# A change to a kernel

A Trainium2 kernel in raw Bass. Each change is traced through the code before it is run; then its result is given, and at the end why.

## The inputs

From the reference program:

~~~python
kernel_name = 'mk_gnn_ffn_d2_gnn_r16_b7a4e7'
~~~

The reference program's inputs, by name, type and shape:

~~~text
x: float32 [6250, 256]
src: int32 [100000]
dst: int32 [100000]
edge_attr_64: float32 [100000, 64]
L0_gnn_W_fc: float32 [256, 256]
L0_gnn_W_e: float32 [64, 256]
L0_gnn_attn_h: float32 [8, 32]
L0_gnn_attn_e: float32 [8, 32]
L0_gnn_attn_t: float32 [8, 32]
L0_gnn_bias: float32 [8, 32]
L0_ffn_sW1: float32 [256, 256]
L0_ffn_sb1: float32 [256]
L0_ffn_sW2: float32 [256, 128]
L0_ffn_sb2: float32 [128]
L0_ffn_sW3: float32 [128, 256]
L0_ffn_sb3: float32 [256]
L0_ffn_eW1: float32 [4, 256, 128]
L0_ffn_eb1: float32 [4, 128]
L0_ffn_eW2: float32 [4, 128, 64]
L0_ffn_eb2: float32 [4, 64]
L0_ffn_eW3: float32 [4, 64, 256]
L0_ffn_eb3: float32 [4, 256]
L0_ffn_gW: float32 [256, 4]
L0_ffn_gb: float32 [4]
L1_gnn_W_src: float32 [256, 256]
L1_gnn_gamma: float32 [256]
L1_gnn_beta: float32 [256]
L1_ffn_router_w: float32 [32, 256]
L1_ffn_router_b: float32 [32]
L1_ffn_W1: float32 [32, 256, 64]
L1_ffn_b1: float32 [32, 64]
L1_ffn_W2: float32 [32, 64, 256]
L1_ffn_b2: float32 [32, 256]
~~~

## The kernel

This version passes the check below. Parts that the changes do not touch are left out, as marked.

~~~python
from contextlib import ExitStack, contextmanager
import concourse.bass as bass
from concourse import mybir
fp32 = mybir.dt.float32
bf16 = mybir.dt.bfloat16
i32 = mybir.dt.int32
u32 = mybir.dt.uint32
ALU = mybir.AluOpType
ACT = mybir.ActivationFunctionType
AX = mybir.AxisListType
P = 125
N, E, D = 6250, 100000, 256
NT = N // P
ES = E // P
KD = D // 128
H0, HD = 8, 32
DE = 64
NG, SH1, SH2, EH1, EH2 = 4, 256, 128, 128, 64
NE, EH = 32, 64
HB = NE * EH // 128
NR = N + P
QB = 100
UT = 16
EPS = 1e-5
SLOPE = 0.2
LOW = -1.0e30
SKIP = 4000000
GT = 2
GC = GT * P
ds = bass.ds
# ... lines 31 to 44 stand in the diff
    def dram(name, shape, dt=fp32):
        return nc.dram_tensor(name, shape, dt, kind="Internal").ap()
    FT = dram("ft_rows", (N, D + H0))
    ETD = dram("et_rows", (N, H0))
    STARTD = dram("et_at_starts", (E, H0))
    PRED = dram("score_parts", (E, H0))
    CONTD = dram("edge_goes_on", (E,))
    RANKD = dram("edge_rank", (E,))
    RSUMD = dram("sums_by_rank", (N, D))
    XND = dram("normed_rows", (N, D))
    with ctx:
        def sb(stack, name, shape, dt=fp32):
            return stack.enter_context(nc.sbuf_tensor(name, shape, dt))
# ... lines 58 to 60 left out
        def sem(name):
            current[-1][1].append(current[-1][0].enter_context(nc.semaphore(name)))
            return current[-1][1][-1]
        def gather_sem(name):
            return ctx.enter_context(nc.semaphore(name))
        @contextmanager
        def phase():
            with ExitStack() as stack:
                current.append((stack, []))
                yield
                with nc.Block() as block:
                    @block.sync
                    def _(sp):
                        for one in current[-1][1]:
                            sp.sem_clear(one)
                current.pop()
        def sems(name, n):
            return [sem(f"{name}{k}") for k in range(n)]
        sem.gather = lambda name, n=1: [gather_sem(f"{name}{k}") for k in range(n)]
        pace = {e: ctx.enter_context(nc.semaphore(f"pace_{e}")) for e in ("pe", "act", "dve", "pool", "sp")}
# ... lines 81 to 83 left out
        iota = sb(ctx, "iota", [128, 128])
# ... lines 85 to 91 left out
        SRCT = sb(ctx, "SRCT", [P, ES], i32)
        RELT = sb(ctx, "RELT", [P, ES])
        BASEI = sb(ctx, "BASEI", [1, ES], i32)
# ... lines 95 to 103 left out
        with phase(), ExitStack() as s:
            ACC = sb(s, "ACC0", [128, KD * NR])
            attend(nc, sb, ps, sem, sems, pace, FT, PRED, CONTD, ident, iota, SRCT, RELT, BASEI, ACC)
            rank_rows(nc, sb, ps, sem, sems, pace, "a", ident, None, ACC, RSUMD)
        X = sb(ctx, "X", [P, NT * D])
# ... lines 109 to 113 left out
        with phase(), ExitStack() as s:
            norm_stats(nc, sb, sem, "c", X, MEAN, RSTD, epsc)
            store_normed(nc, sb, sem, sems, pace, X, MEAN, RSTD, XND)
            ACC = sb(s, "ACC1", [128, KD * NR])
# ... lines 118 to 161 left out
            def _(act):
                act.wait_ge(stats_done, 1)
                nc.scalar.activation(SD[:, :], MV[:, :, 1], ACT.Sqrt, bias=epsc[0:P, :]).then_inc(sd_done, 1)
# ... lines 165 to 207 left out
            def _(dve):
                with dve.Fori(0, NT // GT) as g:
                    for k in range(GT):
                        hold(dve, xn_free[k], g + 1, pace["dve"])
                        i = g * GT + k
                        nc.vector.tensor_scalar(xn[k][:, :], X[:, ds(i * D, D)], MEAN[:, ds(i, 1)],
                                                RSTD[:, ds(i, 1)], ALU.subtract, ALU.mult).then_inc(xn_ready[k], 1)
# ... lines 215 to 260 left out
def prepare_edges(nc, sb, ps, sem, sems, pace, src, dst, edge_attr, W_e, attn_e, ident, iota, below,
                  ETD, STARTD, PRED, CONTD, RANKD, DEG, RDEG, FIRSTI, RANKI, SRCT, RELT, BASEI):
    C = 16
    NCH = ES // C
    with ExitStack() as s:
# ... lines 266 to 270 left out
        with ExitStack() as t:
# ... lines 272 to 282 left out
            pQ = ps(t, "pQ", [128, 512])
# ... lines 284 to 332 left out
                def _(pe):
                    pe.wait_ge(prep, 2)
                    for b in range(ES // QB):
                        if b:
                            pe.wait_ge(qc, b)
                        nc.tensor.transpose(pQ[0:P, 0:QB], QF[:, b, :], ident[0:QB, 0:QB]).then_inc(qt, 1)
# ... lines 339 to 341 left out
            hot, hot_free = sems("hot", 2), sems("hot_free", 2)
# ... lines 343 to 345 left out
                def _(sp):
                    with sp.Fori(0, NCH // 2) as g:
                        for k in range(2):
                            hold(sp, e_free[k], g + 1, pace["sp"])
                            j = (g * 2 + k) * (C * DE)
                            sp.dma_start(ebuf[k][:, :], ev[:, ds(j, C * DE)]).then_inc(e_in[k], 16)
# ... lines 352 to 431 left out
                def _(pe):
                    pe.wait_ge(tot, 1)
                    for n in range(2):
                        last = nc.tensor.matmul(pQ[0:P, n:n + 1], below[0:P, 0:P], TOT[:, n:n + 1], start=True, stop=True)
                    last.then_inc(pre, 1)
# ... lines 437 to 461 left out
        with ExitStack() as t:
# ... lines 463 to 478 left out
            with nc.Block() as block:
                @block.gpsimd
                def _(pool):
                    pool.indirect_dma_start(C0[:, :], None, ETD[:, :],
                                            bass.IndirectOffsetOnAxis(ap=DXI[:, 1:2], axis=0)).then_inc(c0_in, 16)
# ... lines 484 to 507 left out
                def _(dve):
                    nc.vector.tensor_tensor(CONT[:, :], DX[:, 1:ES + 1], DX[:, 0:ES], ALU.is_equal).then_inc(c_done, 1)
# ... lines 510 to 517 left out
                    nc.vector.tensor_scalar(OFF[:, :], pR[0][0:P, 0:1], 1.0, None, ALU.subtract)
                    dve.drain()
                    nc.vector.tensor_scalar(RK[:, :], RK[:, :], OFF[:, :], None, ALU.add).then_inc(rk_done, 1)
                    dve.wait_ge(in_, 16)
                    dve.wait_ge(c0_in, 16)
                    for h in range(H0):
                        nc.vector.tensor_tensor_scan(head(F, h), CONT[:, :], head(F, h), C0[:, h:h + 1], ALU.mult, ALU.add)
                    dve.drain()
                    nc.vector.tensor_tensor(V[:, :], V[:, :], F[:, :], ALU.add).then_inc(v_done, 1)
                    dve.wait_ge(rq_in, 32)
                    nc.vector.tensor_copy(BASEI[:, :], BASEF[:, :])
                    nc.vector.tensor_copy(OFFQ[:, :], RQ[:, :, 0])
                    dve.drain()
                    for b in range(ES // QB):
                        last = nc.vector.tensor_scalar(RQ[:, b, :], RQ[:, b, :], OFFQ[:, b:b + 1], None, ALU.subtract)
                    last.then_inc(rq_done, 1)
                    for b in range(ES // QB):
                        dve.wait_ge(rt, b + 1)
# ... lines 536 to 547 stand in the diff
        CT = sb(s, "CTU", [128, P + 1])
        PEN = sb(s, "PENU", [128, P + 1])
        U = {n: sb(s, f"U_{n}", [128, P]) for n in ("f", "b", "m", "ex", "fs", "bs", "a", "first", "rest")}
        WHOLE = sb(s, "WHOLE", [128, NCH])
        ATT = sb(s, "ATT", [P, H0, UT])
        HSEL = sb(s, "HSEL", [128, H0])
        MSEL = sb(s, "MSEL", [128, UT])
        HSELT = sb(s, "HSELT", [H0, 128])
        FSEL = sb(s, "FSEL", [H0, KD, 128])
        Q = sb(s, "Qends", [128, 6, UT])
        QS = sb(s, "QS", [H0, 6, UT])
# ... lines 559 to 569 stand in the diff
        NBK = 4
        pA = [ps(s, f"apA{m}", [128, 512]) for m in range(NBK)]
        MQ, SQ, FQ, GQ, CQ, WQ = range(6)
        ld, sel, sel2 = sem("parts_in"), sem("sel_set"), sem("sel_T")
# ... lines 574 to 584 stand in the diff
                    nc.gpsimd.memset(one[:, :], 1.0).then_inc(sel, 1)
                nc.gpsimd.memset(FSEL[:, :, :], 1.0).then_inc(sel, 1)
                pool.wait_ge(sel, 3)
                n = 3
                for one, pat, base, mul in ((HSEL, [[-UT, H0]], 0, 1), (HSEL, [[UT, H0]], UT - 1, -1),
                                            (HSELT, [[1, 128]], 0, -UT), (HSELT, [[-1, 128]], UT - 1, UT)):
                    nc.gpsimd.affine_select(out=one[:, :], in_=one[:, :], compare_op=ALU.is_ge, fill=0.0,
# ... lines 592 to 594 left out
                for sign, base in ((1, 0), (-1, HD - 1)):
                    nc.gpsimd.affine_select(out=FSEL[:, :, :], in_=FSEL[:, :, :], compare_op=ALU.is_ge, fill=0.0, base=base,
                                            pattern=[[128 * sign, KD], [sign, 128]], channel_multiplier=-HD * sign).then_inc(sel, 1)
                    n += 1
                    pool.wait_ge(sel, n)
                nc.gpsimd.iota(BU[:, :], pattern=[[-1, UT]], base=0, channel_multiplier=1,
                               allow_small_or_imprecise_dtypes=True).then_inc(sel2, 1)
            @block.vector
            def _(dve):
                nc.vector.memset(CONTU[:, NCH * P:NCH * P + 1], 0.0)
# ... lines 605 to 610 stand in the diff
                dve.drain()
# ... lines 612 to 645 stand in the diff
                    nc.scalar.activation(PEN[:, :], CONTU[:, ds(c * P, P + 1)], ACT.Identity, bias=LOWC[:, :],
                                         scale=-LOW).then_inc(pen_ready, 1)
                def exponentials(c):
                    hold(act, v_ready, c + 1, pace["act"])
                    nc.scalar.activation(U["ex"][:, :], U["m"][:, :], ACT.Exp).then_inc(x_ready, 1)
                def chain(c):
                    hold(act, xa_ready, c + 1, pace["act"])
                    nc.scalar.activation(XA[:, :, :], XA[:, :, :], ACT.Exp).then_inc(xe_ready, 1)
                def attention(c):
# ... lines 655 to 685 stand in the diff
                    hold(pe, e_ready, c + 1, pace["pe"])
                    nc.tensor.transpose(pU[:, 0:P], SC[:, :, :].rearrange("p h m -> p (h m)"),
                                        ident[0:P, 0:P]).then_inc(u_ready, 1)
                def ends(c):
                    hold(pe, q_ready, c + 1, pace["pe"])
                    nc.tensor.matmul(pQ[0:H0, 0:6 * UT], HSEL[:, :], Q[:, :, :].rearrange("p q m -> p (q m)"),
                                     start=True, stop=True).then_inc(qs_ready, 1)
# ... lines 693 to 717 stand in the diff
                                                    HOT[k][:, m, :], start=True, stop=True)
# ... lines 719 to 822 stand in the diff
        G = [[sb(s, f"G{tag}{k}_{m}", [P, D]) for m in range(K)] for k in range(2)]
        HOT = [sb(s, f"HOT{tag}{k}", [P, K, P]) for k in range(2)]
        idx = [sb(s, f"idx{tag}{k}", [P, K], i32) for k in range(2)]
        pA = [ps(s, f"pA{tag}{m}", [128, 512]) for m in range(K)]
        g_in = [sem.gather(f"rows_in_{tag}{k}", K) for k in range(2)]
        g_free, idx_ready = sems(f"rows_free_{tag}", 2), sems(f"idx_ready_{tag}", 2)
        hot, prod = sems(f"onehot_{tag}", 2), sems(f"prod_{tag}", K)
        hot_free, pfree = sems(f"onehot_free_{tag}", 2), sems(f"sum_bank_free_{tag}", K)
        with nc.Block() as block:
            @block.gpsimd
            def _(pool):
                with pool.Fori(0, ES // (2 * K)) as g:
                    for k in range(2):
                        hold(pool, g_free[k], g + 1, pace["pool"])
                        nc.gpsimd.tensor_copy(idx[k][:, :], SRCT[:, ds((g * 2 + k) * K, K)]).then_inc(idx_ready[k], 1)
                        hold(pool, idx_ready[k], g + 1, pace["pool"])
                        for m in range(K):
                            pool.indirect_dma_start(G[k][m][:, :], None, TABLE[:, :],
                                                    bass.IndirectOffsetOnAxis(ap=idx[k][:, m:m + 1], axis=0)
                                                    ).then_inc(g_in[k][m], 16)
            @block.tensor
            def _(pe):
                for k in range(2):
                    pe.sem_inc(hot_free[k], 1)
                    pe.sem_inc(g_free[k], 1)
# ... lines 848 to 861 left out
            def _(dve):
# ... lines 863 to 865 left out
                regs = [dve.alloc_register(f"base_{tag}{m}") for m in range(K)]
                acc = ACC[:, :].rearrange("p (c r) -> p c r", c=KD)
# ... lines 868 to 940 left out
def add_attention(nc, sb, sem, sems, pace, x, RSUMD, RANKI, bias, X):
    K = 5
    b_in = sem("bias_in")
    with ExitStack() as s:
        Y = [sb(s, f"Y{k}", [P, K * D]) for k in range(2)]
        idx = [sb(s, f"yidx{k}", [P, K], i32) for k in range(2)]
        BI = sb(s, "BI", [P, D])
        y_in, y_free, idx_ready = sem.gather("y_in", 2), sems("y_free", 2), sems("yidx_ready", 2)
        with nc.Block() as block:
            @block.sync
            def _(sp):
                xv = x.rearrange("(p i) d -> p (i d)", i=NT)
                sp.dma_start(X[0:112, :], xv[0:112, :], max_dma_last_dim=4096).then_inc(b_in, 16)
                sp.dma_start(X[112:P, :], xv[112:P, :], max_dma_last_dim=4096).then_inc(b_in, 16)
                sp.dma_start(BI[:, :], bias.rearrange("h d -> (h d)").partition_broadcast(P)).then_inc(b_in, 16)
                sp.wait_ge(b_in, 48)
# ... lines 957 to 991 left out
            def _(dve):
                with dve.Fori(0, NT // 2) as g:
                    for k in range(2):
                        hold(dve, n_out[k], g * 16 + 16, pace["dve"])
                        i = g * 2 + k
                        nc.vector.tensor_scalar(row[k][:, :], X[:, ds(i * D, D)], MEAN[:, ds(i, 1)],
                                                RSTD[:, ds(i, 1)], ALU.subtract, ALU.mult).then_inc(n_ready[k], 1)
# ... lines 999 to 1009 left out
def gated_experts(nc, sb, ps, sem, sems, pace, sW1, sb1, sW2, sb2, sW3, sb3, eW1, eb1, eW2, eb2, eW3, eb3, gW, gb,
                  X, MEAN, RSTD, ident, ones):
    NB = NG * EH2 // 128
    with ExitStack() as s:
# ... lines 1014 to 1044 left out
        xn_ready, t_ready, x_ready = sem("fxn_ready"), sem("fxT_psum"), sem("fxT_ready")
        l_ready, w_ready, wt_ready, wt_copied, wb_ready, ex_ready, gx_ready = (
            sem("glogits"), sem("gweights"), sem("gwT"), sem("gwT_copied"), sem("gw_spread"), sem("gexp"), sem("gexp_in"))
# ... lines 1048 to 1146 left out
                def first(g, k):
                    normed(g)
                    gates(g)
# ... lines 1150 to 1177 left out
                def first(g, k):
                    normed(g, k)
                    exp_gates(g)
# ... lines 1181 to 1229 left out
                def first(g, k):
                    turn(g)
                    logits(g, k)
# ... lines 1233 to 1272 left out
def mean_layer(nc, sb, ps, sem, sems, pace, RSUMD, RANKI, RDEG, gamma, beta, X, MEAN, RSTD, ident, epsc):
    K = 5
    with ExitStack() as s:
# ... lines 1276 to 1280 left out
        SC = sb(s, "SC", [128, KD])
        SH = sb(s, "SH", [128, KD])
        Y = [sb(s, f"mY{k}", [P, K * D]) for k in range(2)]
        idx = [sb(s, f"midx{k}", [P, K], i32) for k in range(2)]
# ... lines 1285 to 1288 left out
        w_in, y_in, y_free, idx_ready = sem("bn_w_in"), sem.gather("my_in", 2), sems("my_free", 2), sems("midx_ready", 2)
        x_ready, z_ready, t_ready, b_read = (sems("mxn_ready", K), sems("mz_ready", K), sems("mz_T", K),
                                             sems("mz_copied", K))
        with nc.Block() as block:
            @block.sync
            def _(sp):
                sp.dma_start(GA[:, :], gamma.rearrange("(k p) -> p k", p=128), allow_slow_non_contiguous=True).then_inc(w_in, 16)
                sp.dma_start(BE[:, :], beta.rearrange("(k p) -> p k", p=128), allow_slow_non_contiguous=True).then_inc(w_in, 16)
                sp.wait_ge(w_in, 32)
# ... lines 1298 to 1332 left out
            def _(act):
                with act.Fori(0, NT // K) as g:
                    for m in range(K):
                        hold(act, t_ready[m], g + 1, pace["act"])
                        nc.scalar.activation(Z[:, :, ds((g * K + m) * P, P)],
                                             pT[m][:, 0:2 * P].rearrange("p (c q) -> p c q", c=KD), ACT.Copy).then_inc(b_read[m], 1)
# ... lines 1339 to 1367 left out
            def _(act):
                act.wait_ge(agg, 1)
                nc.scalar.activation(SC[:, :], SH[:, :], ACT.Sqrt, bias=epsc[:, :]).then_inc(sq, 1)
# ... lines 1371 to 1395 left out
            def _(dve):
                with dve.Fori(0, NT // K) as g:
                    for m in range(K):
                        hold(dve, zt_ready[m], g + 2, pace["dve"])
                        v = X[:, ds((g * K + m) * D, D)]
                        nc.vector.tensor_tensor(v, v, pT[m][0:P, 0:D], ALU.add).then_inc(zx_done[m], 1)
# ... lines 1402 to 1406 left out
        RW = sb(s, "RW", [128, KD, NE])
# ... lines 1408 to 1428 left out
        xn_ready, t_ready, x_ready, l_ready, oh_ready, ot_ready, ot_copied = (
            sem("txn_ready"), sem("txT_psum"), sem("txT_ready"), sem("logits"), sem("onehot_ready"), sem("onehot_T"),
            sem("onehot_Tcopied"))
# ... lines 1432 to 1453 left out
            def _(pool):
                nc.gpsimd.memset(OFFM[:, :, :], LOW).then_inc(o_set, 1)
                pool.wait_ge(o_set, 1)
                nc.gpsimd.affine_select(out=OFFM[:, :, :], in_=OFFM[:, :, :], compare_op=ALU.not_equal, fill=0.0, base=0,
                                        pattern=[[-1, NE], [0, EH]], channel_multiplier=1)
            @block.tensor
            def _(pe):
                pe.wait_ge(w_in, 16 * 13)
                for c in range(KD):
                    last = nc.tensor.transpose(pT[:, c * NE:(c + 1) * NE], RWN[:, c * 128:(c + 1) * 128], ident[0:NE, 0:NE])
                last.then_inc(rt, 1)
            @block.vector
            def _(dve):
                dve.wait_ge(rt, 1)
                nc.vector.tensor_copy(RW[:, :, :], pT[:, 0:KD * NE].rearrange("p (c e) -> p c e", e=NE))
# ... lines 1469 to 1542 left out
                def first(g, k):
                    turn(g)
                    logits(g, k)
                    choice(g)
# ... lines 1547 to 1607 left out
~~~

## The check

Each version is built for the chip and then run in the instruction-level simulator with its race detector on. The run must end, and the outputs must be finite and agree with the reference within bounds. A version can fail by a data race, a semaphore race, a deadlock, NaN or inf, wrong values, a read of memory that it has not written, or a refusal by the build. The simulator fills memory that was never written with NaN and refuses most reads of bytes that still belong to an earlier tile. The race detector takes semaphore waits and drains, with what follows from them, as order. Queue order serves between TensorE's matmuls and transposes, except in the row-tile case below; on another engine it does not order a compute instruction's write after an earlier compute instruction's read, whatever the distance. It also counts as data races, when nothing orders them, two engines on one PSUM bank and 32-partition quadrant, reads included; two matmuls from different row tiles of one tiling mode into one bank and quadrant; and two Pool instructions in which different Q7 cores both read or both write the same 16 partitions, the cores being counted from each operand's start partition. A wait on an engine's compute instruction covers its earlier compute instructions. Most reads of SBUF or PSUM bytes last written under another tensor's name are refused, padding included.

## Change 1, to the kernel above

~~~diff
--- before.py
+++ after.py
@@ -31,14 +31,20 @@
 def hold(eng, sem, value, pace):
     eng.wait_ge(sem, value)
     eng.sem_inc(pace, 1)
+def rotate(eng, n, slots, first, rest):
+    first(0, 0, 0)
+    loops = (n - 1) // slots
+    with eng.Fori(0, loops) as i:
+        for k in range(slots):
+            rest(i * slots + k, k, i, True)
+    for c in range(loops * slots, n):
+        rest(c, c % slots, c // slots, c < n - 1)
 def alternate(eng, n, first, rest):
     first(0, 0)
     with eng.Fori(0, (n - 1) // 2) as i:
         rest(i * 2, 0, True)
         rest(i * 2 + 1, 1, True)
-    if n % 2 == 0:
-        rest(n - 2, 0, True)
-    rest(n - 1, (n - 1) % 2, False)
+    rest(n - 1, 0, False)
 def program(nc, x, src, dst, edge_attr, W_fc, W_e, attn_h, attn_e, attn_t, bias, sW1, sb1, sW2, sb2, sW3, sb3,
             eW1, eb1, eW2, eb2, eW3, eb3, gW, gb, W_src, gamma, beta, router_w, router_b, W1, b1, W2, b2, out):
     ctx = ExitStack()
@@ -536,12 +542,14 @@
                         nc.vector.tensor_copy(RELT[:, b * QB:(b + 1) * QB], pR[b % 2][0:P, 0:QB]).then_inc(rtc, 1)
 def attend(nc, sb, ps, sem, sems, pace, FT, PRED, CONTD, ident, iota, SRCT, RELT, BASEI, ACC):
     NCH = ES // UT
+    SL = 3
+    HT = UT // 2
     RW = D + H0
     with ExitStack() as s:
-        G = [sb(s, f"G{k}", [P, UT, RW]) for k in range(2)]
-        idx = [sb(s, f"aidx{k}", [P, UT], i32) for k in range(2)]
-        HOT = [sb(s, f"AHOT{k}", [P, UT, P]) for k in range(2)]
-        PRE = sb(s, "PRE", [P, ES * H0])
+        G = [sb(s, f"G{k}", [P, UT, RW]) for k in range(SL)]
+        idx = [sb(s, f"aidx{k}", [P, UT], i32) for k in range(SL)]
+        HOT = [sb(s, f"AHOT{k}", [P, UT, P]) for k in range(SL)]
+        PRE = [sb(s, f"PRE{k}", [P, UT, H0]) for k in range(SL)]
         CONTU = sb(s, "CONTU", [128, NCH * P + 1])
         LOWC = sb(s, "LOWC", [128, 1])
         SC = sb(s, "SCT", [P, H0, UT])
@@ -559,11 +567,15 @@
         MR = sb(s, "MR", [H0, UT + 1])
         TR = sb(s, "TR", [H0, UT + 1])
         XA = sb(s, "XA", [H0, 3, UT])
-        R = {n: sb(s, f"R_{n}", [H0, UT]) for n in ("pw", "pc", "mn", "d0", "d1", "ta", "sb", "sn", "al", "be")}
-        FC = sb(s, "FC", [128, UT, KD])
+        R = {n: sb(s, f"R_{n}", [H0, UT]) for n in ("pw", "pc", "mn", "d0", "d1", "ta", "sb", "sn", "al", "be", "aw", "an")}
+        FC = [sb(s, f"FC{h}", [128, KD, HT]) for h in range(2)]
+        LC = [sb(s, f"LC{h}", [128, KD, HT]) for h in range(2)]
+        VAL = [sb(s, f"VAL{h}", [128, KD, HT]) for h in range(2)]
+        FT1 = sb(s, "FT1", [128, KD, HT])
         BU = sb(s, "BU", [128, UT])
         BU1 = sb(s, "BU1", [128, 1])
-        AL = [sb(s, f"AL{k}", [128, KD, UT]) for k in range(2)]
+        WP = sb(s, "WP", [H0, UT + 1])
+        AL = [sb(s, f"AL{k}", [128, 2, KD, UT]) for k in range(SL)]
         pU = ps(s, "pU", [128, 512])
         pQ = ps(s, "apQ", [128, 512])
         pV = ps(s, "apV", [128, 512])
@@ -574,11 +586,10 @@
         with nc.Block() as block:
             @block.sync
             def _(sp):
-                sp.dma_start(PRE[:, :].rearrange("p (t h) -> p t h", h=H0), PRED.rearrange("(t p) h -> p t h", p=P)).then_inc(ld, 16)
                 cv = CONTD.rearrange("(c m j) -> m c j", m=UT, j=P)
                 for h in range(H0):
                     sp.dma_start(CONTU[h * UT:(h + 1) * UT, 0:NCH * P].rearrange("m (c j) -> m c j", j=P), cv).then_inc(ld, 16)
-                sp.wait_ge(ld, 16 * (H0 + 1))
+                sp.wait_ge(ld, 16 * H0)
             @block.gpsimd
             def _(pool):
                 for one in (HSEL, HSELT):
@@ -605,6 +616,10 @@
                 nc.vector.memset(ACC[:, :], 0.0)
                 nc.vector.memset(MSEL[:, :], 0.0)
                 nc.vector.memset(LOWC[:, :], LOW)
+                nc.vector.memset(WP[:, :], 0.0)
+                for one in (FC[1], LC[1], VAL[1]):
+                    nc.vector.memset(one[:, :, :], 0.0)
+                nc.vector.memset(AL[SL - 1][:, :, :, :], 0.0)
                 nc.vector.memset(MR[:, :], LOW)
                 nc.vector.memset(TR[:, :], 1.0)
                 dve.wait_ge(sel2, 1)
@@ -612,34 +627,47 @@
                 for h in range(H0):
                     nc.vector.scalar_tensor_tensor(MSEL[:, :], BU[:, :], float(h * UT), MSEL[:, :], ALU.is_equal, ALU.add)
                     dve.drain()
-                dve.wait_ge(ld, 16 * (H0 + 1))
+                dve.wait_ge(ld, 16 * H0)
                 nc.vector.tensor_reduce(WHOLE[:, :], CONTU[:, 0:NCH * P].rearrange("p (c j) -> p c j", j=P), AX.X, ALU.min)
-        g_in, g_free, idx_ready = sem.gather("arows", 2), sems("arows_free", 2), sems("aidx_ready", 2)
+        g_in, pre_in = sem.gather("arows", SL), sems("pre_in", SL)
+        g_free, idx_ready, pre_free = sem("arows_free"), sem("aidx_ready"), sem("pre_free")
         e_ready, u_ready, v_ready, x_ready = sem("scores_T"), sem("scores_U"), sem("scores_less_max"), sem("scores_exp")
         pen_ready, q_ready, qs_ready = sem("pen_ready"), sem("ends_ready"), sem("ends_by_head")
         xa_ready, xe_ready, s_ready, su_ready = sem("chain_args"), sem("chain_exp"), sem("shares_ready"), sem("shares_U")
         a_ready, at_ready, att_ready = sem("attn_U"), sem("attn_T"), sem("attn_ready")
-        hot, hot_free, w_ready = sems("ahot", 2), sems("ahot_free", 2), sems("aweighted", 2)
+        hot, hot_free, w_ready = sem("ahot"), sem("ahot_free"), sem("aweighted")
+        fc_ready, val_ready = sems("firsts_ready", 2), sems("firsts_done", 2)
         prod, pfree = sems("aprod", NBK), sems("abank_free", NBK)
         CPB = UT // NBK
         WB = 4
+        WG = UT // WB
+        def slots_of(k, i):
+            return (k + 1) % SL, i + (k + 1) // SL
         with nc.Block() as block:
             @block.gpsimd
             def _(pool):
-                with pool.Fori(0, NCH // 2) as g:
-                    for k in range(2):
-                        hold(pool, g_free[k], g * (UT // WB) + 1, pace["pool"])
-                        nc.gpsimd.tensor_copy(idx[k][:, :], SRCT[:, ds((g * 2 + k) * UT, UT)]).then_inc(idx_ready[k], 1)
-                        hold(pool, idx_ready[k], g + 1, pace["pool"])
-                        for m in range(UT):
-                            if m and m % WB == 0:
-                                hold(pool, g_free[k], g * (UT // WB) + m // WB + 1, pace["pool"])
-                            pool.indirect_dma_start(G[k][:, m, :], None, FT[:, :],
-                                                    bass.IndirectOffsetOnAxis(ap=idx[k][:, m:m + 1], axis=0)
-                                                    ).then_inc(g_in[k], 16)
+                def gather(c, k, i, more=True):
+                    hold(pool, g_free, c * WG + 1, pace["pool"])
+                    nc.gpsimd.tensor_copy(idx[k][:, :], SRCT[:, ds(c * UT, UT)]).then_inc(idx_ready, 1)
+                    hold(pool, idx_ready, c + 1, pace["pool"])
+                    for m in range(UT):
+                        if m and m % WB == 0:
+                            hold(pool, g_free, c * WG + m // WB + 1, pace["pool"])
+                        pool.indirect_dma_start(G[k][:, m, :], None, FT[:, :],
+                                                bass.IndirectOffsetOnAxis(ap=idx[k][:, m:m + 1], axis=0)
+                                                ).then_inc(g_in[k], 16)
+                rotate(pool, NCH, SL, lambda c, k, i: None, gather)
+            @block.sync
+            def _(sp):
+                pv = PRED.rearrange("(t p) h -> p t h", p=P)
+                def load(c, k, i, more=True):
+                    hold(sp, pre_free, c + 1, pace["sp"])
+                    sp.dma_start(PRE[k][:, :, :], pv[:, ds(c * UT, UT), :]).then_inc(pre_in[k], 16)
+                sp.sem_inc(pre_free, SL)
+                rotate(sp, NCH, SL, lambda c, k, i: None, load)
             @block.scalar
             def _(act):
-                regs = [act.alloc_register(f"abase{m}") for m in range(UT)]
+                regs = [[act.alloc_register(f"abase{h}_{m}") for m in range(HT)] for h in range(2)]
                 acc = ACC[:, :].rearrange("p (c r) -> p c r", c=KD)
                 def penalties(c):
                     nc.scalar.activation(CT[:, :], CONTU[:, ds(c * P, P + 1)], ACT.Copy)
@@ -655,31 +683,46 @@
                     hold(act, at_ready, c + 1, pace["act"])
                     nc.scalar.activation(ATT[:, :, :], pV[0:P, 0:128].rearrange("p (h m) -> p h m", m=UT),
                                          ACT.Copy).then_inc(att_ready, 1)
-                def first(c, k):
+                def first(c, k, i):
+                    act.sem_inc(fc_ready[1], 1)
                     for step in (penalties, exponentials, chain, attention):
                         step(c)
-                def rest(c, k, more):
-                    steps = {0: penalties, 4: exponentials, 9: chain, 13: attention}
-                    act.load(regs, BASEI[0:1, ds(c * UT, UT)])
-                    for m in range(UT):
-                        if more and m in steps:
-                            steps[m](c + 1)
-                        b = m % NBK
-                        hold(act, prod[b], c * CPB + m // NBK + 1, pace["act"])
-                        r = act.snap(regs[m], min_val=0, max_val=N - 1)
-                        sums = pA[b][:, 0:2 * P].rearrange("p (c r) -> p c r", c=KD)
-                        nc.scalar.activation(FC[:, m, :], sums[:, :, 0], ACT.Copy)
-                        nc.scalar.activation(acc[:, :, ds(r + 1, P - 1)], sums[:, :, 1:P], ACT.Copy).then_inc(pfree[b], 1)
-                        act.drain()
-                        for f in range(KD):
-                            nc.scalar.activation(acc[:, f, ds(r, 1)], acc[:, f, ds(r, 1)], ACT.Identity,
-                                                 bias=FC[:, m, f:f + 1], scale=AL[k][:, f, m:m + 1])
-                alternate(act, NCH, first, rest)
+                def finish(h, n):
+                    hold(act, val_ready[h], n, pace["act"])
+                    for j in range(HT):
+                        r = act.snap(regs[h][j], min_val=0, max_val=N - 1)
+                        nc.scalar.activation(acc[:, :, ds(r, 1)], VAL[h][:, :, j:j + 1], ACT.Copy)
+                def rest(c, k, i, more):
+                    steps = {0: penalties, 3: exponentials, 9: chain}
+                    for h in range(2):
+                        act.load(regs[h], BASEI[0:1, ds(c * UT + h * HT, HT)])
+                        for j in range(HT):
+                            m = h * HT + j
+                            if more and m in steps:
+                                steps[m](c + 1)
+                            b = m % NBK
+                            hold(act, prod[b], c * CPB + m // NBK + 1, pace["act"])
+                            r = act.snap(regs[h][j], min_val=0, max_val=N - 1)
+                            sums = pA[b][:, 0:2 * P].rearrange("p (c r) -> p c r", c=KD)
+                            act.drain()
+                            nc.scalar.activation(LC[h][:, :, j:j + 1], acc[:, :, ds(r, 1)], ACT.Copy)
+                            nc.scalar.activation(FC[h][:, :, j:j + 1], sums[:, :, 0:1], ACT.Copy)
+                            nc.scalar.activation(acc[:, :, ds(r + 1, P - 1)], sums[:, :, 1:P], ACT.Copy).then_inc(pfree[b], 1)
+                        hold(act, pfree[NBK - 1], c * CPB + (h + 1) * (CPB // 2) + 1, pace["act"])
+                        act.sem_inc(fc_ready[h], 1)
+                        if h == 0:
+                            finish(1, c + 1)
+                        else:
+                            finish(0, c + 1)
+                    if more:
+                        attention(c + 1)
+                act.load(regs[1], BASEI[0:1, 0:HT])
+                rotate(act, NCH, SL, first, rest)
+                finish(1, NCH + 1)
             @block.tensor
             def _(pe):
-                for k in range(2):
-                    pe.sem_inc(g_free[k], UT // WB)
-                    pe.sem_inc(hot_free[k], 1)
+                pe.sem_inc(g_free, SL * WG)
+                pe.sem_inc(hot_free, SL)
                 for b in range(NBK):
                     pe.sem_inc(pfree[b], 1)
                 def scores(c):
@@ -693,25 +736,26 @@
                 def shares(c):
                     hold(pe, s_ready, c + 1, pace["pe"])
                     nc.tensor.matmul(pQ[:, 128:128 + UT], HSELT[:, :], R["be"][:, :], start=True, stop=True)
-                    for f in range(KD):
-                        last = nc.tensor.matmul(pQ[:, 160 + f * UT:160 + (f + 1) * UT], FSEL[:, f, :], R["al"][:, :],
-                                                start=True, stop=True)
+                    for n, v in enumerate((R["aw"], R["an"])):
+                        for f in range(KD):
+                            o = 160 + (n * KD + f) * UT
+                            last = nc.tensor.matmul(pQ[:, o:o + UT], FSEL[:, f, :], v[:, :], start=True, stop=True)
                     last.then_inc(su_ready, 1)
                 def attention(c):
                     hold(pe, a_ready, c + 1, pace["pe"])
                     nc.tensor.transpose(pV[0:P, 0:128], U["a"][:, :], ident[:, :]).then_inc(at_ready, 1)
-                def first(c, k):
+                def first(c, k, i):
                     for step in (scores, ends, shares, attention):
                         step(c)
-                def rest(c, k, more):
-                    steps = {1: scores, 6: ends, 10: shares, 13: attention}
-                    hold(pe, hot[k], c + 2 - k, pace["pe"])
+                def rest(c, k, i, more):
+                    steps = {0: scores, 5: ends, 11: shares, 14: attention}
+                    hold(pe, hot, c * 2 + 2, pace["pe"])
                     for m in range(UT):
                         if more and m in steps:
                             steps[m](c + 1)
                         b = m % NBK
                         if m % WB == 0:
-                            hold(pe, w_ready[k], (c - k) * (UT // WB // 2) + m // WB + 1, pace["pe"])
+                            hold(pe, w_ready, c * WG + m // WB + 1, pace["pe"])
                         hold(pe, pfree[b], c * CPB + m // NBK + 1, pace["pe"])
                         for f in range(KD):
                             last = nc.tensor.matmul(pA[b][:, f * P:(f + 1) * P], G[k][:, m, f * 128:(f + 1) * 128],
@@ -719,104 +763,159 @@
                         last.then_inc(prod[b], 1)
                         if m % WB == WB - 1:
                             hold(pe, prod[b], c * CPB + m // NBK + 1, pace["pe"])
-                            pe.sem_inc(g_free[k], 1)
-                    pe.sem_inc(hot_free[k], 1)
-                alternate(pe, NCH, first, rest)
+                            pe.sem_inc(g_free, 1)
+                    pe.sem_inc(hot_free, 1)
+                rotate(pe, NCH, SL, first, rest)
             @block.vector
             def _(dve):
-                with dve.Fori(0, NCH // 2) as g:
-                    for k in range(2):
-                        c = g * 2 + k
-                        hold(dve, g_in[k], g * (16 * UT) + 16 * UT, pace["dve"])
-                        nc.vector.tensor_tensor(SC[:, :, :].rearrange("p h m -> p m h"), G[k][:, :, D:RW],
-                                                PRE[:, ds(c * (UT * H0), UT * H0)].rearrange("p (m h) -> p m h", h=H0), ALU.add)
-                        dve.drain()
-                        nc.vector.scalar_tensor_tensor(SC[:, :, :], SC[:, :, :], SLOPE, SC[:, :, :], ALU.mult,
-                                                       ALU.max).then_inc(e_ready, 1)
-                        hold(dve, hot_free[k], g + 1, pace["dve"])
-                        def onehots(h):
-                            n = UT // 2
-                            nc.vector.tensor_tensor(HOT[k][:, h * n:(h + 1) * n, :],
-                                                    iota[0:P, 0:P].unsqueeze(1).to_broadcast([P, n, P]),
-                                                    RELT[:, ds(c * UT + h * n, n)].unsqueeze(2).to_broadcast([P, n, P]),
-                                                    ALU.is_equal).then_inc(hot[k], 1)
-                        hold(dve, u_ready, c + 1, pace["dve"])
-                        hold(dve, pen_ready, c + 1, pace["dve"])
-                        nc.vector.tensor_tensor_scan(U["f"][:, :], PEN[:, 0:P], pU[:, 0:P], LOW, ALU.add, ALU.max)
-                        nc.vector.tensor_tensor_scan(U["b"][:, ::-1], PEN[:, 1:P + 1][:, ::-1], pU[:, 0:P][:, ::-1], LOW,
-                                                     ALU.add, ALU.max)
-                        dve.drain()
-                        nc.vector.tensor_tensor(U["m"][:, :], U["f"][:, :], U["b"][:, :], ALU.max)
-                        dve.drain()
-                        nc.vector.tensor_tensor(U["m"][:, :], pU[:, 0:P], U["m"][:, :], ALU.subtract).then_inc(v_ready, 1)
-                        onehots(0)
-                        ct, ct1 = CT[:, 0:P], CT[:, 1:P + 1]
-                        nc.vector.tensor_tensor_scan(U["first"][:, :], ct, ct, 1.0, ALU.mult, ALU.min)
-                        dve.drain()
-                        nc.vector.tensor_scalar(U["rest"][:, :], U["first"][:, :], -1.0, 1.0, ALU.mult, ALU.add)
-                        hold(dve, x_ready, c + 1, pace["dve"])
-                        nc.vector.tensor_tensor_scan(U["fs"][:, :], ct, U["ex"][:, :], 0.0, ALU.mult, ALU.add)
-                        nc.vector.tensor_tensor_scan(U["bs"][:, ::-1], ct1[:, ::-1], U["ex"][:, ::-1], 0.0, ALU.mult, ALU.add)
-                        dve.drain()
-                        for n, v in ((MQ, U["f"][:, P - 1:P]), (SQ, U["fs"][:, P - 1:P]), (FQ, U["b"][:, 0:1]),
-                                     (GQ, U["bs"][:, 0:1]), (CQ, CT[:, 0:1]), (WQ, WHOLE[:, ds(c, 1)])):
-                            last = nc.vector.tensor_scalar(Q[:, n, :], MSEL[:, :], v, None, ALU.mult)
-                        last.then_inc(q_ready, 1)
-                        nc.vector.tensor_tensor(U["m"][:, :], U["fs"][:, :], U["ex"][:, :], ALU.subtract)
-                        dve.drain()
-                        nc.vector.tensor_tensor(U["m"][:, :], U["m"][:, :], U["bs"][:, :], ALU.add)
-                        dve.drain()
-                        nc.vector.reciprocal(U["m"][:, :], U["m"][:, :])
-                        hold(dve, qs_ready, c + 1, pace["dve"])
-                        nc.vector.tensor_copy(QS[:, :, :], pQ[0:H0, 0:6 * UT].rearrange("p (q m) -> p q m", m=UT))
-                        dve.drain()
-                        nc.vector.tensor_scalar(R["pw"][:, :], QS[:, WQ, :], 1.0, -LOW, ALU.subtract, ALU.mult)
-                        nc.vector.tensor_scalar(R["pc"][:, :], QS[:, CQ, :], 1.0, -LOW, ALU.subtract, ALU.mult)
-                        dve.drain()
-                        nc.vector.tensor_tensor_scan(MR[:, 1:UT + 1], R["pw"][:, :], QS[:, MQ, :], MR[:, 0:1], ALU.add, ALU.max)
-                        dve.drain()
-                        nc.vector.tensor_tensor(R["pc"][:, :], R["pc"][:, :], MR[:, 0:UT], ALU.add)
-                        dve.drain()
-                        nc.vector.tensor_tensor(R["mn"][:, :], R["pc"][:, :], QS[:, FQ, :], ALU.max)
-                        nc.vector.tensor_copy(MR[:, 0:1], MR[:, UT:UT + 1])
-                        dve.drain()
-                        nc.vector.tensor_tensor(XA[:, 0, :], R["pc"][:, :], R["mn"][:, :], ALU.subtract)
-                        nc.vector.tensor_tensor(XA[:, 1, :], QS[:, FQ, :], R["mn"][:, :], ALU.subtract)
-                        dve.drain()
-                        nc.vector.tensor_tensor(XA[:, 2, :], XA[:, 1, :], QS[:, WQ, :], ALU.mult).then_inc(xa_ready, 1)
-                        nc.vector.tensor_tensor(U["a"][:, :], U["ex"][:, :], U["m"][:, :], ALU.mult)
-                        onehots(1)
-                        hold(dve, xe_ready, c + 1, pace["dve"])
-                        nc.vector.tensor_tensor(R["d0"][:, :], XA[:, 0, :], QS[:, WQ, :], ALU.mult)
-                        nc.vector.tensor_tensor(R["d1"][:, :], XA[:, 2, :], QS[:, SQ, :], ALU.mult)
-                        nc.vector.tensor_tensor(R["sb"][:, :], XA[:, 1, :], QS[:, GQ, :], ALU.mult)
-                        dve.drain()
-                        nc.vector.tensor_tensor_scan(TR[:, 1:UT + 1], R["d0"][:, :], R["d1"][:, :], TR[:, 0:1], ALU.mult, ALU.add)
-                        dve.drain()
-                        nc.vector.tensor_tensor(R["ta"][:, :], TR[:, 0:UT], XA[:, 0, :], ALU.mult)
-                        dve.drain()
-                        nc.vector.tensor_tensor(R["sn"][:, :], R["ta"][:, :], R["sb"][:, :], ALU.add)
-                        nc.vector.tensor_copy(TR[:, 0:1], TR[:, UT:UT + 1])
-                        dve.drain()
-                        nc.vector.reciprocal(R["sn"][:, :], R["sn"][:, :])
-                        dve.drain()
-                        nc.vector.tensor_tensor(R["al"][:, :], R["ta"][:, :], R["sn"][:, :], ALU.mult)
-                        nc.vector.tensor_tensor(R["be"][:, :], R["sb"][:, :], R["sn"][:, :], ALU.mult).then_inc(s_ready, 1)
-                        hold(dve, su_ready, c + 1, pace["dve"])
-                        nc.vector.tensor_tensor(BU[:, :], pQ[:, 128:128 + UT], MSEL[:, :], ALU.mult)
-                        dve.drain()
-                        nc.vector.tensor_reduce(BU1[:, :], BU[:, :], AX.X, ALU.add)
-                        dve.drain()
-                        nc.vector.scalar_tensor_tensor(U["rest"][:, :], U["first"][:, :], BU1[:, 0:1], U["rest"][:, :],
-                                                       ALU.mult, ALU.add)
-                        dve.drain()
-                        nc.vector.tensor_tensor(U["a"][:, :], U["a"][:, :], U["rest"][:, :], ALU.mult).then_inc(a_ready, 1)
-                        nc.vector.tensor_copy(AL[k][:, :, :], pQ[:, 160:160 + KD * UT].rearrange("p (f m) -> p f m", m=UT))
+                def scores(c, k, i):
+                    hold(dve, g_in[k], i * (16 * UT) + 16 * UT, pace["dve"])
+                    hold(dve, pre_in[k], i * 16 + 16, pace["dve"])
+                    nc.vector.tensor_tensor(SC[:, :, :].rearrange("p h m -> p m h"), G[k][:, :, D:RW], PRE[k][:, :, :], ALU.add)
+                    dve.drain()
+                    dve.sem_inc(pre_free, 1)
+                    nc.vector.scalar_tensor_tensor(SC[:, :, :], SC[:, :, :], SLOPE, SC[:, :, :], ALU.mult,
+                                                   ALU.max).then_inc(e_ready, 1)
+                def onehots(c, k, h):
+                    if h == 0:
+                        hold(dve, hot_free, c + 1, pace["dve"])
+                    nc.vector.tensor_tensor(HOT[k][:, h * HT:(h + 1) * HT, :],
+                                            iota[0:P, 0:P].unsqueeze(1).to_broadcast([P, HT, P]),
+                                            RELT[:, ds(c * UT + h * HT, HT)].unsqueeze(2).to_broadcast([P, HT, P]),
+                                            ALU.is_equal).then_inc(hot, 1)
+                def maxima(c):
+                    hold(dve, u_ready, c + 1, pace["dve"])
+                    hold(dve, pen_ready, c + 1, pace["dve"])
+                    nc.vector.tensor_tensor_scan(U["f"][:, :], PEN[:, 0:P], pU[:, 0:P], LOW, ALU.add, ALU.max)
+                    nc.vector.tensor_tensor_scan(U["b"][:, ::-1], PEN[:, 1:P + 1][:, ::-1], pU[:, 0:P][:, ::-1], LOW,
+                                                 ALU.add, ALU.max)
+                    dve.drain()
+                    nc.vector.tensor_tensor(U["m"][:, :], U["f"][:, :], U["b"][:, :], ALU.max)
+                    dve.drain()
+                    nc.vector.tensor_tensor(U["m"][:, :], pU[:, 0:P], U["m"][:, :], ALU.subtract).then_inc(v_ready, 1)
+                    nc.vector.tensor_tensor_scan(U["first"][:, :], CT[:, 0:P], CT[:, 0:P], 1.0, ALU.mult, ALU.min)
+                def sums(c):
+                    nc.vector.tensor_scalar(U["rest"][:, :], U["first"][:, :], -1.0, 1.0, ALU.mult, ALU.add)
+                    hold(dve, x_ready, c + 1, pace["dve"])
+                    nc.vector.tensor_tensor_scan(U["fs"][:, :], CT[:, 0:P], U["ex"][:, :], 0.0, ALU.mult, ALU.add)
+                    nc.vector.tensor_tensor_scan(U["bs"][:, ::-1], CT[:, 1:P + 1][:, ::-1], U["ex"][:, ::-1], 0.0,
+                                                 ALU.mult, ALU.add)
+                    dve.drain()
+                    for n, v in ((MQ, U["f"][:, P - 1:P]), (SQ, U["fs"][:, P - 1:P]), (FQ, U["b"][:, 0:1]),
+                                 (GQ, U["bs"][:, 0:1]), (CQ, CT[:, 0:1]), (WQ, WHOLE[:, ds(c, 1)])):
+                        last = nc.vector.tensor_scalar(Q[:, n, :], MSEL[:, :], v, None, ALU.mult)
+                    last.then_inc(q_ready, 1)
+                    nc.vector.tensor_tensor(U["m"][:, :], U["fs"][:, :], U["ex"][:, :], ALU.subtract)
+                    dve.drain()
+                    nc.vector.tensor_tensor(U["m"][:, :], U["m"][:, :], U["bs"][:, :], ALU.add)
+                    dve.drain()
+                    nc.vector.reciprocal(U["m"][:, :], U["m"][:, :])
+                def joint_maxima(c):
+                    hold(dve, qs_ready, c + 1, pace["dve"])
+                    nc.vector.tensor_copy(QS[:, :, :], pQ[0:H0, 0:6 * UT].rearrange("p (q m) -> p q m", m=UT))
+                    dve.drain()
+                    nc.vector.tensor_scalar(R["pw"][:, :], QS[:, WQ, :], 1.0, -LOW, ALU.subtract, ALU.mult)
+                    nc.vector.tensor_scalar(R["pc"][:, :], QS[:, CQ, :], 1.0, -LOW, ALU.subtract, ALU.mult)
+                    nc.vector.tensor_copy(WP[:, 1:UT + 1], QS[:, WQ, :])
+                    dve.drain()
+                    nc.vector.tensor_tensor_scan(MR[:, 1:UT + 1], R["pw"][:, :], QS[:, MQ, :], MR[:, 0:1], ALU.add, ALU.max)
+                    dve.drain()
+                    nc.vector.tensor_tensor(R["pc"][:, :], R["pc"][:, :], MR[:, 0:UT], ALU.add)
+                    dve.drain()
+                    nc.vector.tensor_tensor(R["mn"][:, :], R["pc"][:, :], QS[:, FQ, :], ALU.max)
+                    nc.vector.tensor_copy(MR[:, 0:1], MR[:, UT:UT + 1])
+                    dve.drain()
+                    nc.vector.tensor_tensor(XA[:, 0, :], R["pc"][:, :], R["mn"][:, :], ALU.subtract)
+                    nc.vector.tensor_tensor(XA[:, 1, :], QS[:, FQ, :], R["mn"][:, :], ALU.subtract)
+                    dve.drain()
+                    nc.vector.tensor_tensor(XA[:, 2, :], XA[:, 1, :], QS[:, WQ, :], ALU.mult).then_inc(xa_ready, 1)
+                    nc.vector.tensor_tensor(U["a"][:, :], U["ex"][:, :], U["m"][:, :], ALU.mult)
+                def joint_shares(c):
+                    hold(dve, xe_ready, c + 1, pace["dve"])
+                    nc.vector.tensor_tensor(R["d0"][:, :], XA[:, 0, :], QS[:, WQ, :], ALU.mult)
+                    nc.vector.tensor_tensor(R["d1"][:, :], XA[:, 2, :], QS[:, SQ, :], ALU.mult)
+                    nc.vector.tensor_tensor(R["sb"][:, :], XA[:, 1, :], QS[:, GQ, :], ALU.mult)
+                    dve.drain()
+                    nc.vector.tensor_tensor_scan(TR[:, 1:UT + 1], R["d0"][:, :], R["d1"][:, :], TR[:, 0:1], ALU.mult, ALU.add)
+                    dve.drain()
+                    nc.vector.tensor_tensor(R["ta"][:, :], TR[:, 0:UT], XA[:, 0, :], ALU.mult)
+                    dve.drain()
+                    nc.vector.tensor_tensor(R["sn"][:, :], R["ta"][:, :], R["sb"][:, :], ALU.add)
+                    nc.vector.tensor_copy(TR[:, 0:1], TR[:, UT:UT + 1])
+                    dve.drain()
+                    nc.vector.reciprocal(R["sn"][:, :], R["sn"][:, :])
+                    dve.drain()
+                    nc.vector.tensor_tensor(R["al"][:, :], R["ta"][:, :], R["sn"][:, :], ALU.mult)
+                    nc.vector.tensor_tensor(R["be"][:, :], R["sb"][:, :], R["sn"][:, :], ALU.mult)
+                    dve.drain()
+                    nc.vector.tensor_tensor(R["aw"][:, :], R["al"][:, :], WP[:, 0:UT], ALU.mult)
+                    dve.drain()
+                    nc.vector.tensor_tensor(R["an"][:, :], R["al"][:, :], R["aw"][:, :], ALU.subtract).then_inc(s_ready, 1)
+                    nc.vector.tensor_copy(WP[:, 0:1], WP[:, UT:UT + 1])
+                def attention(c, k):
+                    hold(dve, su_ready, c + 1, pace["dve"])
+                    nc.vector.tensor_tensor(BU[:, :], pQ[:, 128:128 + UT], MSEL[:, :], ALU.mult)
+                    dve.drain()
+                    nc.vector.tensor_reduce(BU1[:, :], BU[:, :], AX.X, ALU.add)
+                    dve.drain()
+                    nc.vector.scalar_tensor_tensor(U["rest"][:, :], U["first"][:, :], BU1[:, 0:1], U["rest"][:, :],
+                                                   ALU.mult, ALU.add)
+                    dve.drain()
+                    nc.vector.tensor_tensor(U["a"][:, :], U["a"][:, :], U["rest"][:, :], ALU.mult).then_inc(a_ready, 1)
+                    nc.vector.tensor_copy(AL[k][:, :, :, :],
+                                          pQ[:, 160:160 + 2 * KD * UT].rearrange("p (n f m) -> p n f m", f=KD, m=UT))
+                def weight(c, k, n):
+                    if n == 0:
                         hold(dve, att_ready, c + 1, pace["dve"])
-                        for m in range(0, UT, WB):
-                            v = G[k][:, m:m + WB, 0:D].rearrange("p m (h d) -> p m h d", d=HD)
-                            nc.vector.tensor_tensor(v, v, ATT[:, :, m:m + WB].rearrange("p h m -> p m h").unsqueeze(3)
-                                                    .to_broadcast([P, WB, H0, HD]), ALU.mult).then_inc(w_ready[k], 1)
+                    m = n * WB
+                    v = G[k][:, m:m + WB, 0:D].rearrange("p m (h d) -> p m h d", d=HD)
+                    nc.vector.tensor_tensor(v, v, ATT[:, :, m:m + WB].rearrange("p h m -> p m h").unsqueeze(3)
+                                            .to_broadcast([P, WB, H0, HD]), ALU.mult).then_inc(w_ready, 1)
+                def firsts(n, k, h):
+                    a = slice(h * HT, (h + 1) * HT)
+                    hold(dve, fc_ready[h], n, pace["dve"])
+                    nc.vector.tensor_tensor(FT1[:, :, :], LC[h][:, :, :], AL[k][:, 1, :, a], ALU.mult)
+                    dve.drain()
+                    nc.vector.tensor_tensor(FT1[:, :, :], FT1[:, :, :], FC[h][:, :, :], ALU.add)
+                    dve.drain()
+                    for f in range(KD):
+                        last = nc.vector.tensor_tensor_scan(VAL[h][:, f, :], AL[k][:, 0, f, a], FT1[:, f, :],
+                                                            VAL[1 - h][:, f, HT - 1:HT], ALU.mult, ALU.add)
+                    last.then_inc(val_ready[h], 1)
+                def first(c, k, i):
+                    scores(c, k, i)
+                    maxima(c)
+                    onehots(c, k, 0)
+                    sums(c)
+                    joint_maxima(c)
+                    onehots(c, k, 1)
+                    joint_shares(c)
+                    attention(c, k)
+                def rest(c, k, i, more):
+                    n, (kn, rn) = c + 1, slots_of(k, i)
+                    if more:
+                        scores(n, kn, rn)
+                    weight(c, k, 0)
+                    if more:
+                        maxima(n)
+                    weight(c, k, 1)
+                    if more:
+                        onehots(n, kn, 0)
+                    firsts(c + 1, (k - 1) % SL, 1)
+                    if more:
+                        sums(n)
+                    weight(c, k, 2)
+                    if more:
+                        joint_maxima(n)
+                    weight(c, k, 3)
+                    if more:
+                        onehots(n, kn, 1)
+                    firsts(c + 1, k, 0)
+                    if more:
+                        joint_shares(n)
+                        attention(n, kn)
+                rotate(dve, NCH, SL, first, rest)
+                firsts(NCH + 1, (NCH - 1) % SL, 1)
 def sum_segments(nc, sb, ps, sem, sems, pace, tag, TABLE, iota, SRCT, RELT, BASEI, ACC):
     K = 8
     with ExitStack() as s:
~~~

### Trace

1. The diff, hunk by hunk.
   - `rotate` is added. `alternate` loses its even-`n` branch.
   - `attend` sizes: three slots of `G`, `idx`, `HOT` and `AL`. `PRE` becomes three small buffers.
   - `FC`, `LC` and `VAL` come in halves. `FT1`, `WP`, `R["aw"]` and `R["an"]` are new.
   - The first block no longer loads `PRE`, and it gains memsets of `WP`, `FC[1]`, `LC[1]`, `VAL[1]` and `AL[2]`.
   - Semaphores: `g_free`, `idx_ready`, `hot`, `hot_free` and `w_ready` become single. `pre_in`, `pre_free`, `fc_ready` and `val_ready` are new.
   - Pool gathers through `rotate`, and SP loads `PRE`.
   - ScalarE collects first columns and finishes them later. TensorE makes two share products in `pQ` 160:224.
   - VectorE is split into functions and runs one chunk ahead.

2. Trip counts. `NCH` = 50, so `loops` = 49//3 = 16, and the loop covers chunks 0..47. The tail is chunk 48 (slot 0, i 16, more True) and chunk 49 (slot 1, i 16, more False). `slots_of(2, i)` gives (0, i+1), which is right. `alternate` needs an odd `n`. Its visible bodies step `GT` = 2 blocks of the 50, which suggests 25, and then the last slot is 0. The calls themselves are left out.

3. Space. `G` adds 16896 B, `HOT` 8000 B, and `PRE` gives back 25600 - 1536 = 24064 B. The small tensors add about 1.1 KB. Growth is about 2 KB, so it likely still fits; no full sum is made here.

4. Gather ring: can Pool overwrite a slot still in use? Credits start at `SL * WG` = 12. Chunk c, quarter q waits for 4c+q+1, so chunk 3 quarter 0 needs 13, which is TensorE's release of chunk 0 quarter 0. That release follows `w_ready`, which follows VectorE's full `g_in[0]` wait and its score read. `idx[k]` is safe by the same chain. The last wait on `g_in[1]` is 17 × 256 = 4352, the exact total.

5. `PRE` ring: SP adds 3 and waits for c+1. Chunk 3 needs 4, so it needs VectorE's `dve.sem_inc(pre_free, 1)`, which stands after a drain of the add that read `PRE[0]`. SP's own increment of 3 stands before its waits in SP's queue and already meets the early waits of chunks 0, 1 and 2. Closed.

6. PSUM. Share products end at column 160 + 64 = 224, inside one bank. The next `ends` writes `pQ` after `q_ready`, which follows the `AL` copy in VectorE's queue. `pV` is rewritten after `a_ready` of the next chunk, which follows VectorE's wait on `att_ready`. No conflict appears.

7. ScalarE columns. Each tile drains, reads `acc` at r, copies the first column, and writes from r+1. `hold(act, pfree[NBK - 1], ...)` waits for 4c+3, then 4c+5, counting the initial credit. These are the completions of tiles 7 and 15, so `fc_ready` covers `LC` and `FC`. `finish(1, c + 1)` uses `regs[1]` before its reload.

8. VectorE, first chunk: is each result ordered before its reader? `maxima(0)` ends with `tensor_tensor_scan(U["first"][:, :], ...)`, after the instruction that carries `v_ready`. Then `onehots(0, 0, 0)` waits on `hot_free`, already 3 from TensorE's own increment, and writes `HOT[0]`. Then `sums(0)` begins with `tensor_scalar(U["rest"][:, :], U["first"][:, :], ...)`. The old code had `dve.drain()` between scan and reader, and that drain is gone. The `x_ready` wait stands after the reader, and `x_ready` derives from `v_ready`, which precedes the scan. Nothing orders the pair except the queue. The Trainium skill's Vector engine page says the pipeline DRAIN does not make a same-engine read-after-write safe. It also says one intervening VectorE op removed the staleness on silicon. The check, however, counts waits and drains as order.

9. The same pair in the steady state: between `maxima(n)` and `sums(n)` stands `firsts(c + 1, ..., 1)`, which has two drains. So the loop trips close; only the prologue's chunk 0 is open, and it runs on every schedule.

10. Initial values of the carried columns. `rest(0)` calls `firsts(1, 2, 1)`. `FC[1]`, `LC[1]` and `AL[2]` are zero from the first block. The scan's initial operand is `VAL[1 - h][:, f, HT - 1:HT]`, that is `VAL[0]` column 7. The memset loop names only `VAL[1]`, and `VAL[0]` is first written later, in `firsts(1, 0, 0)`. The state is 0 × unwritten + 0. The scan would put that into `VAL[1]`, and `finish(1, 1)` would copy it into `acc`. It also seeds `firsts(1, 0, 0)`. The read is refused, whether or not an earlier tensor wrote those bytes. This is a second certain fault, met after step 8's.

11. Last chunk, c = 49, more False. `firsts(50, 0, 1)` ends with scans that read `FT1`. Two `weight` calls follow without a drain. `firsts(50, 1, 0)` waits `fc_ready[0]` ≥ 50 and writes `FT1`. Does that wait cover the scans? ScalarE raises `fc_ready[0]` after tiles 0..7, which need only `w_ready` of quarters 0 and 1, both before the scans, and it does so before `finish(1, 50)` waits on `val_ready[1]`. It does not cover them. A write after an earlier read on VectorE, unordered, is a data race under the check. On earlier trips the drains of `sums` and `joint_maxima` close it.

12. The closing `firsts(NCH + 1, 1, 1)` repeats the pattern. It waits `fc_ready[1]` ≥ 51, raised before `finish(0, 50)`, so `FT1` is rewritten with the scans of `firsts(50, 1, 0)` unordered.

13. Weighing. Rings, banks and space hold. The earliest fault is the unordered `U["first"]` write and read in chunk 0, with two further races on `FT1` at the end, independent of data. The unwritten `VAL[0]` comes between them and would show as a refused read if the first pair were tolerated. The forecast is a data race, with a refused read as the main alternative.

Verdict before the run: it fails with a data race (chance of passing: 4 in 100).

### Result

The version failed with a data race.

~~~text
RaceCondition: Single-core race (core 0)
READ(U_first) without proper synchronization with prior op WRITE(U_first) which is DVE instruction #406, but this READ is only synchronized with DVE instructions through #404.
Prior Instruction I-4530 : DVE TensorScalarPtr out=[dt.float32@U_first_set:[[125, 128], [1, 125]]] in=[dt.float32@CTU_set:[[126, 128], [1, 125]], 1, dt.float32@CTU_set:[[126, 128], [1, 125]]] op0=AluOpType.mult reverse0=False op1=AluOpType.min reverse1=False apply_transpose=False is_tensor_scalar_addr=False is_scalar_tensor_tensor=True is_tensor_tensor_scan=True negate_second_output=False 
Current Instruction I-4534 : DVE TensorScalarPtr out=[dt.float32@U_rest_set:[[125, 128], [1, 125]]] in=[dt.float32@U_first_set:[[125, 128], [1, 125]], -1, 1] op0=AluOpType.mult reverse0=False op1=AluOpType.add reverse1=False apply_transpose=False is_tensor_scalar_addr=False is_scalar_tensor_tensor=False is_tensor_tensor_scan=False negate_second_output=False 
~~~

## Trying a fix

Step 8 found it: I-4530 is the `U["first"]` scan (#406), I-4534 its reader in `sums(0)`, synchronized only through #404. A drain opening `sums` supplies the order. Steps 10, 11 and 12 name further faults: `VAL[0]` needs zeros, and `firsts` a drain before rewriting `FT1`.

~~~diff
--- before.py
+++ after.py
@@ -618,5 +618,5 @@
                 nc.vector.memset(LOWC[:, :], LOW)
                 nc.vector.memset(WP[:, :], 0.0)
-                for one in (FC[1], LC[1], VAL[1]):
+                for one in (FC[1], LC[1], VAL[0]):
                     nc.vector.memset(one[:, :, :], 0.0)
                 nc.vector.memset(AL[SL - 1][:, :, :, :], 0.0)
@@ -796,4 +796,5 @@
                     nc.vector.tensor_tensor_scan(U["first"][:, :], CT[:, 0:P], CT[:, 0:P], 1.0, ALU.mult, ALU.min)
                 def sums(c):
+                    dve.drain()
                     nc.vector.tensor_scalar(U["rest"][:, :], U["first"][:, :], -1.0, 1.0, ALU.mult, ALU.add)
                     hold(dve, x_ready, c + 1, pace["dve"])
@@ -875,4 +876,5 @@
                     a = slice(h * HT, (h + 1) * HT)
                     hold(dve, fc_ready[h], n, pace["dve"])
+                    dve.drain()
                     nc.vector.tensor_tensor(FT1[:, :, :], LC[h][:, :, :], AL[k][:, 1, :, a], ALU.mult)
                     dve.drain()
~~~

The drain in `sums` orders the scan before its reader on every path, and the one in `firsts` orders old scans before `FT1` is rewritten. `VAL[0]` starts at zero; `VAL[1]` needs no memset, since `firsts(1, 2, 1)` writes it whole before any read. Space and semaphore counts stay the same. The remaining risk is a fault past chunk 0 that the early stop hid, most likely in the deferred `finish` writes. Chance of passing: 80 in 100.

The patched version passed the check.

The patched version passed, so with these drains and the cleared `VAL[0]` nothing is left that the check catches; no hunk was tested alone, and it was not run on a chip. The patch cures the fault. The added drains also run in the loop, where others already order both pairs. A drain in `first`, between `maxima(c)` and `sums(c)`, would serve for `U["first"]`.

## Why change 1 failed

The check's rule decides: waits and drains order, queue position on VectorE does not. Before the change, a `dve.drain()` stood directly between scan and reader. The Trainium skill's Vector engine page agrees that the pipeline flush alone does not make such a read safe, but measured that one intervening VectorE op removed the staleness. The one-hot op intervenes here, so likely only the checker objects; not run on a chip.

The trace in hindsight. The forecast was right. Step 8 decided it and named the reported pair; step 9 rightly limited it to chunk 0.

Of the faults that steps 8, 10, 11 and 12 name, the failing run settles step 8's alone. It did not reach what step 10 says of `VAL[0]` column 7 or what steps 11 and 12 say of `FT1`. The patched version mends all of these together, so its pass does not prove each one singly. By the code they hold: `VAL[0]` has no writer before `firsts(1, 2, 1)` reads it, and no wait or drain orders the last two rewrites of `FT1` after the scans.

Step 2's odd `n` for `alternate` rests on calls left out. Its ground for the guess is not printed either: no printed body for `alternate` steps `GT` blocks, and the printed loop over `NT // GT` is a plain `Fori`.

To carry over. When straight-line code of an engine other than TensorE is cut into functions and interleaved, check each pair of accesses to the same bytes of which at least one writes, in the prologue and the tail separately, because the waits or drains that close it in the steady loop may come from a call missing there.
